# A change to a kernel

A Trainium2 kernel in Tile for eight cores. Each change is traced through the code before it is run; then its result is given, and at the end why.

## The inputs

From the reference program:

~~~python
kernel_name = 'mk_xattn_ffn_d1_seqx_r4_e6dd6f'
~~~

The reference program's inputs, by name, type and shape, before any split over the cores:

~~~text
x: bfloat16 [32, 128, 512]
ctx_2048: bfloat16 [32, 128, 512]
mask_Bx1xSxS_fk0: bfloat16 [32, 1, 128, 128]
L0_xattn_Wq: bfloat16 [512, 512]
L0_xattn_Wk: bfloat16 [512, 512]
L0_xattn_Wv: bfloat16 [512, 512]
L0_xattn_Wo: bfloat16 [512, 512]
L0_xattn_gate: bfloat16 [1, 32, 1, 1]
L0_ffn_router_w: bfloat16 [8, 512]
L0_ffn_w1: bfloat16 [8, 704, 512]
L0_ffn_w2: bfloat16 [8, 512, 352]
~~~

## The kernel

This version passes the check below.

~~~python
import numpy as np
from contextlib import ExitStack
from concourse import mybir
import concourse.bass as bass
from concourse.replica_groups import get_cc_xor_peer_info
BF = mybir.dt.bfloat16
F32 = mybir.dt.float32
ACT = mybir.ActivationFunctionType
ALU = mybir.AluOpType
AX = mybir.AxisListType
ENG = mybir.EngineType
GROUP = [list(range(8))]
ALLC = ("core_a", "core_b", "hbm")
MT = [(0, 128), (128, 128), (256, 96)]
def input_shard_spec():
    return {
        "x": (ALLC, None, None),
        "ctx_2048": (ALLC, None, None),
        "mask_Bx1xSxS_fk0": (ALLC, None, None, None),
        "L0_ffn_w1": (ALLC, None, None),
        "L0_ffn_w2": (ALLC, None, None),
    }
def _consts():
    inv = 1.0 / 10000.0 ** (np.arange(0, 16, 2, dtype=np.float32) / 16)
    f = np.outer(np.arange(128, dtype=np.float32), inv).astype(np.float32)
    c, s = np.cos(f), np.sin(f)
    cos = np.concatenate([c, c], -1)
    sin = np.concatenate([-s, s], -1)
    rope = np.stack([cos * 0.25, sin * 0.25, cos, sin], 1).astype(np.float32)
    ident = np.eye(128, dtype=np.float32)
    sel = np.zeros((8, 8, 128), np.float32)
    for e in range(8):
        sel[e, e] = 1.0
    return rope, ident, sel
def kernel(tc, ins, outs):
    nc = tc.nc
    x, ctx, mask = ins["x"], ins["ctx_2048"], ins["mask_Bx1xSxS_fk0"]
    out = outs[0]
    rope_np, ident_np, sel_np = _consts()
    rope_d = nc.inline_tensor(rope_np.reshape(128, 64), "rope_c")
    ident_d = nc.inline_tensor(ident_np, "ident_c")
    sel_d = nc.inline_tensor(sel_np.reshape(8, 1024), "sel_c")
    with ExitStack() as es:
        P1 = es.enter_context(tc.sbuf_pool(name="const", bufs=1))
        W3 = es.enter_context(tc.sbuf_pool(name="work3", bufs=4))
        ea = ExitStack()
        PA = ea.enter_context(tc.sbuf_pool(name="attn", bufs=1))
        WK = ea.enter_context(tc.sbuf_pool(name="work", bufs=2))
        WB = ea.enter_context(tc.sbuf_pool(name="workb", bufs=1))
        PSC = es.enter_context(tc.psum_pool(name="psc", bufs=4))
        PSO = es.enter_context(tc.psum_pool(name="pso", bufs=1))
        PSM = es.enter_context(tc.psum_pool(name="psm", bufs=2))
        def sc():
            return PSC.tile([128, 512], F32, name="sc")
        def pm():
            return PSM.tile([128, 512], F32, name="pm")
        def pmb():
            return PSM.tile([128, 1024], BF, name="pmb", tag="pm")
        epsb = P1.tile([128, 1], F32, name="epsb")
        nc.vector.memset(epsb[:], 1e-5)
        xs = PA.tile([128, 4, 512], BF, name="xs")
        cs = PA.tile([128, 4, 512], BF, name="cs")
        wq = PA.tile([128, 4, 512], BF, name="wq")
        wk = PA.tile([128, 4, 512], BF, name="wk")
        wv = PA.tile([128, 4, 512], BF, name="wv")
        wo = PA.tile([128, 4, 512], BF, name="wo")
        ident = P1.tile([128, 128], BF, name="ident")
        gt = PA.tile([128, 32], BF, name="gt")
        rope = PA.tile([128, 4, 16], F32, name="rope")
        ms = PA.tile([128, 4, 128], BF, name="ms")
        w1 = PA.tile([128, 6, 512], BF, name="w1")
        w2 = PA.tile([128, 4, 352], BF, name="w2")
        w1d, w2d = ins["L0_ffn_w1"], ins["L0_ffn_w2"]
        wr = lambda n: ins[n].rearrange("(k p) n -> p k n", p=128)
        nc.sync.dma_start(xs[:, 0, :], x[0, :, :])
        nc.gpsimd.dma_start(ident[:], ident_d[:])
        nc.scalar.dma_start(wq[:], wr("L0_xattn_Wq"))
        nc.sync.dma_start(cs[:, 0, :], ctx[0, :, :])
        nc.sync.dma_start(wk[:], wr("L0_xattn_Wk"))
        nc.sync.dma_start(rope[:].rearrange("p a b -> p (a b)"), rope_d[:])
        nc.scalar.dma_start(wv[:], wr("L0_xattn_Wv"))
        nc.sync.dma_start(gt[:], ins["L0_xattn_gate"].rearrange("o h a b -> o (h a b)").broadcast_to([128, 32]))
        nc.sync.dma_start(ms[:], mask.rearrange("b o q k -> q (b o) k"))
        for b in range(1, 4):
            nc.sync.dma_start(xs[:, b, :], x[b, :, :])
            nc.sync.dma_start(cs[:, b, :], ctx[b, :, :])
        for g in range(2):
            for m, (o, n) in enumerate(MT):
                nc.sync.dma_start(w1[:n, g * 3 + m, :], w1d[0, g * 352 + o : g * 352 + o + n, :])
        nc.scalar.dma_start(w2[:], w2d.rearrange("o (a p) i -> p (o a) i", p=128))
        nc.scalar.dma_start(wo[:], wr("L0_xattn_Wo"))
        sel = P1.tile([8, 8, 128], BF, name="sel")
        nc.gpsimd.dma_start(sel[:].rearrange("p a b -> p (a b)"), sel_d[:])
        rw = PA.tile([8, 512], BF, name="rw")
        nc.sync.dma_start(rw[:], ins["L0_ffn_router_w"][:, :])
        gts = PA.tile([128, 32], F32, name="gts")
        nc.scalar.activation(gts[:], gt[:], ACT.Tanh)
        nc.scalar.preload_act_table_set("natural_log_exp_and_others")
        NB = 3
        QA, KA, AKA, VA, AVA = [], [], [], [], []
        for i in range(NB):
            q = PA.tile([128, 32, 32], BF, name=f"qa{i}")
            nc.vector.memset(q[:], 0.0)
            nc.vector.memset(q[:, :, 16:17], 1.0)
            k = PA.tile([128, 32, 32], BF, name=f"ka{i}")
            nc.vector.memset(k[:], 0.0)
            ak = PA.tile([128, 32, 32], BF, name=f"aka{i}")
            nc.vector.memset(ak[:], 0.0)
            nc.vector.memset(ak[:, :, 17:19], 1.0)
            v = PA.tile([128, 32, 17], BF, name=f"va{i}")
            nc.gpsimd.memset(v[:], 1.0)
            av = PA.tile([128, 32, 17], BF, name=f"ava{i}")
            nc.gpsimd.memset(av[:], 1.0)
            QA.append(q); KA.append(k); AKA.append(ak); VA.append(v); AVA.append(av)
        x2 = P1.tile([128, 4, 512], F32, name="x2")
        h2T = P1.tile([128, 4, 512], BF, name="h2T")
        cwT = P1.tile([8, 512], BF, name="cwT")
        negM = PA.tile([128, 4], F32, name="negM")
        mk = PA.tile([128, 4], BF, name="mk")
        def layernorm(dst, src):
            st = WK.tile([128, 6], F32, name="st")
            nc.vector.bn_stats(st[:], src)
            mv = WK.tile([128, 2], F32, name="mv")
            nc.vector.bn_aggr(mv[:], st[:])
            rs = WK.tile([128, 1], F32, name="rs")
            nc.scalar.activation(rs[:], mv[:, 1:2], ACT.Ln, bias=epsb[:])
            nc.scalar.activation(rs[:], rs[:], ACT.Exp, scale=-0.5)
            nc.vector.tensor_scalar(dst, src, mv[:, 0:1], rs[:], ALU.subtract, ALU.mult)
        def transpose4(dst, src):
            pt = pmb()
            for k in range(4):
                nc.tensor.transpose(pt[:, k * 128 : k * 128 + 128], src[:, k * 128 : k * 128 + 128], ident[:])
            nc.scalar.copy(dst, pt[:, :512].rearrange("p (k t) -> p k t", k=4))
        def proj(xT, w):
            p = pm()
            for k in range(4):
                nc.tensor.matmul(p[:], xT[:, k, :], w[:, k, :], start=(k == 0), stop=(k == 3))
            return p
        def transpose8(dst, src):
            pt = pmb()
            for g in range(8):
                nc.tensor.transpose(pt[:, g * 128 : g * 128 + 128], src[:, g * 4 : g * 4 + 4, :].rearrange("p a b -> p (a b)"), ident[:])
            nc.vector.tensor_copy(dst, pt[:].rearrange("p (g t) -> p g t", g=8))
        def ropef(dst, p, c, s):
            qs = WK.tile([128, 32, 16], BF, name="qs")
            nc.scalar.copy(qs[:].rearrange("p h d -> p (h d)"), p[:])
            t1 = WK.tile([128, 32, 16], BF, name="t1")
            t2 = WK.tile([128, 32, 16], BF, name="t2")
            nc.gpsimd.tensor_tensor(t1[:], qs[:], rope[:, c : c + 1, :].broadcast_to([128, 32, 16]), ALU.mult)
            for hf in range(2):
                nc.gpsimd.tensor_tensor(
                    t2[:, :, hf * 8 : hf * 8 + 8], qs[:, :, (1 - hf) * 8 : (1 - hf) * 8 + 8],
                    rope[:, s : s + 1, hf * 8 : hf * 8 + 8].broadcast_to([128, 32, 8]), ALU.mult)
            nc.vector.tensor_tensor(dst, t1[:], t2[:], ALU.add)
        state = {}
        def masks():
            pt = pmb()
            for b in range(4):
                nc.tensor.transpose(pt[:, b * 128 : b * 128 + 128], ms[:, b, :], ident[:])
            nc.vector.tensor_reduce(mk[:], pt[:, :512].rearrange("p (b q) -> p b q", b=4), AX.X, ALU.max)
            nc.vector.tensor_reduce(negM[:], ms[:], AX.X, ALU.max)
            nc.vector.tensor_scalar(negM[:], negM[:], -1.0, None, ALU.mult)
        def front(b):
            i = b % NB
            h = WK.tile([128, 512], BF, name="h")
            layernorm(h[:], xs[:, b, :])
            hT = WK.tile([128, 4, 128], BF, name="hT")
            transpose4(hT[:], h)
            cT = WK.tile([128, 4, 128], BF, name="cT")
            transpose4(cT[:], cs[:, b, :])
            p = proj(hT, wq)
            ropef(QA[i][:, :, 0:16], p, 0, 1)
            p = proj(cT, wk)
            nc.scalar.copy(AKA[i][:, :, 0:16], p[:].rearrange("p (h d) -> p h d", d=16))
            KT = WK.tile([128, 2, 8, 128], BF, name="KT")
            QT = WK.tile([128, 8, 128], BF, name="QT")
            transpose8(KT[:, 1, :, :], AKA[i])
            p = proj(hT, wk)
            ropef(KA[i][:, :, 0:16], p, 2, 3)
            nc.vector.tensor_copy(KA[i][:, :, 16:17], mk[:, b : b + 1].unsqueeze(2).broadcast_to([128, 32, 1]))
            transpose8(QT[:], QA[i])
            p = proj(hT, wv)
            nc.scalar.copy(VA[i][:, :, 0:16], p[:].rearrange("p (h d) -> p h d", d=16))
            p = proj(cT, wv)
            nc.scalar.copy(AVA[i][:, :, 0:16], p[:].rearrange("p (h d) -> p h d", d=16))
            transpose8(KT[:, 0, :, :], KA[i])
            m = WK.tile([128, 32], F32, name="m")
            mr = m[:].rearrange("p (g j) -> p g j", j=4)
            for g4 in range(0, 8, 4):
                for j2 in range(0, 4, 2):
                    ts = [sc(), sc()]
                    for a in range(4):
                        for dj in range(2):
                            j = j2 + dj
                            nc.tensor.matmul(ts[dj][:, a * 128 : a * 128 + 128], QT[32 * j : 32 * j + 16, g4 + a, :],
                                             KT[32 * j : 32 * j + 16, 1, g4 + a, :], start=True, stop=True, skip_group_check=True)
                    for dj in range(2):
                        nc.vector.tensor_reduce(mr[:, g4 : g4 + 4, j2 + dj], ts[dj][:].rearrange("p (a k) -> p a k", a=4), AX.X, ALU.max)
            q = QA[i]
            hi = WK.tile([128, 32], BF, name="hi")
            nc.vector.tensor_scalar(hi[:], m[:], -1.0, None, ALU.mult)
            nc.vector.tensor_copy(q[:, :, 17], hi[:])
            nc.vector.scalar_tensor_tensor(q[:, :, 18], m[:], -1.0, hi[:], ALU.mult, ALU.subtract)
            QT2 = WK.tile([128, 8, 128], BF, name="QT2")
            transpose8(QT2[:], QA[i])
            state[b] = (KT, QT2)
        def back(b):
            i = b % NB
            KT, QT2 = state[b]
            att = WK.tile([128, 512], BF, name="att")
            for g4 in range(0, 8, 4):
                Os = []
                for s in range(2):
                    O = PSO.tile([128, 512], F32, name=f"O{s}")
                    Ov = O[:, : 16 * 17].rearrange("p (h d) -> p h d", d=17)
                    Os.append(Ov)
                    vv = (VA, AVA)[s][i]
                    kc = (17, 19)[s]
                    for j2 in range(0, 4, 2):
                        ts = [sc(), sc()]
                        for a in range(4):
                            for dj in range(2):
                                j = j2 + dj
                                nc.tensor.matmul(ts[dj][:, a * 128 : a * 128 + 128], KT[32 * j : 32 * j + kc, s, g4 + a, :],
                                                 QT2[32 * j : 32 * j + kc, g4 + a, :], start=True, stop=True, skip_group_check=True)
                        for dj in range(2):
                            j = j2 + dj
                            pT = W3.tile([128, 4, 128], BF, name="pT")
                            nc.scalar.activation(pT[:].rearrange("p a k -> p (a k)"), ts[dj][:], ACT.Exp,
                                                 bias=(negM[:, b : b + 1] if s == 0 else 0.0))
                            for a in range(4):
                                hd = (g4 + a) * 4 + j
                                nc.tensor.matmul(Ov[:, a * 4 + j, :], pT[:, a, :], vv[:, hd, :], start=True, stop=True, skip_group_check=True)
                rc = WK.tile([128, 2, 16, 1], F32, name="rc")
                for s in range(2):
                    nc.vector.reciprocal(rc[:, s], Os[s][:, :, 16:17])
                h0 = g4 * 4
                nc.vector.tensor_tensor(rc[:, 1, :, 0], rc[:, 1, :, 0], gts[:, h0 : h0 + 16], ALU.mult)
                o1 = WK.tile([128, 16, 16], F32, name="o1")
                o2 = WK.tile([128, 16, 16], F32, name="o2")
                nc.vector.tensor_tensor(o1[:], Os[0][:, :, 0:16], rc[:, 0].broadcast_to([128, 16, 16]), ALU.mult)
                nc.vector.tensor_tensor(o2[:], Os[1][:, :, 0:16], rc[:, 1].broadcast_to([128, 16, 16]), ALU.mult)
                nc.gpsimd.tensor_tensor(att[:, h0 * 16 : h0 * 16 + 256], o1[:].rearrange("p h d -> p (h d)"),
                                        o2[:].rearrange("p h d -> p (h d)"), ALU.add)
            aT = WK.tile([128, 4, 128], BF, name="aT")
            transpose4(aT[:], att)
            p = proj(aT, wo)
            nc.vector.tensor_tensor(x2[:, b, :], p[:], xs[:, b, :], ALU.add)
            h2 = WK.tile([128, 512], BF, name="h2")
            layernorm(h2[:], x2[:, b, :])
            tsl = slice(b * 128, b * 128 + 128)
            transpose4(h2T[:, :, tsl], h2)
            p = pm()
            for k in range(4):
                nc.tensor.matmul(p[:, :8], h2T[:, k, tsl], rT[:, k, :], start=(k == 0), stop=(k == 3))
            lg = WK.tile([128, 8], F32, name="lg")
            nc.vector.tensor_copy(lg[:], p[:, :8])
            tp = WK.tile([128, 8], F32, name="tp")
            nc.vector.max(tp[:], lg[:])
            nm = WK.tile([128, 1], F32, name="nm")
            nc.vector.tensor_scalar(nm[:], tp[:, 0:1], -1.0, None, ALU.mult)
            ex = WK.tile([128, 8], F32, name="ex")
            nc.scalar.activation(ex[:], lg[:], ACT.Exp, bias=nm[:])
            nc.vector.scalar_tensor_tensor(ex[:], lg[:], tp[:, 1:2], ex[:], ALU.is_ge, ALU.mult)
            sm = WK.tile([128, 1], F32, name="sm")
            nc.vector.tensor_reduce(sm[:], ex[:], AX.X, ALU.add)
            nc.vector.reciprocal(sm[:], sm[:])
            cw = WK.tile([128, 8], BF, name="cw")
            nc.vector.tensor_scalar(cw[:], ex[:], sm[:], None, ALU.mult)
            pt = pmb()
            nc.tensor.transpose(pt[:8, :128], cw[:], ident[:])
            nc.vector.tensor_copy(cwT[:, tsl], pt[:8, :128])
        mine = PA.tile([128, 4352], BF, name="mine")
        every = P1.tile([128, 8, 4352], BF, name="every")
        rT = PA.tile([128, 4, 8], BF, name="rT")
        def weights():
            w1t = mine[:, 0:2816].rearrange("p (k c) -> p k c", k=4)
            w2t = mine[:, 2816:4352].rearrange("p (m c) -> p m c", m=3)
            nc.vector.memset(w2t[96:128, 2, :], 0.0)
            for k in range(4):
                pt = pmb()
                c = 0
                for g in range(2):
                    for m, (o, n) in enumerate(MT):
                        nc.tensor.transpose(pt[:, c : c + n], w1[:n, g * 3 + m, k * 128 : k * 128 + 128], ident[:n, :n])
                        c += n
                nc.vector.tensor_copy(w1t[:, k, :], pt[:, :704])
            for m, (o, n) in enumerate(MT):
                pt = pmb()
                for a in range(4):
                    nc.tensor.transpose(pt[:n, a * 128 : a * 128 + 128], w2[:, a, o : o + n], ident[:])
                nc.vector.tensor_copy(w2t[:n, m, :], pt[:n, :512])
            with tc.collective(replica_groups=GROUP, shared_outs=[every[:]], sems=1) as cc:
                (recv,) = cc.sems
                cc.remote_dma_broadcast_einops(every[:], mine[:], remote_sem=recv, repeat="R p f -> S p R f")
                cc.wait_inc(recv, 16, acquire=[every[:]])
            pt = pmb()
            for k in range(4):
                nc.tensor.transpose(pt[:, k * 8 : k * 8 + 8], rw[:, k * 128 : k * 128 + 128], ident[:8, :8])
            nc.vector.tensor_copy(rT[:].rearrange("p k e -> p (k e)"), pt[:, :32])
        masks()
        front(0)
        weights()
        front(1)
        back(0)
        front(2)
        back(1)
        front(3)
        back(2)
        back(3)
        ea.close()
        PA = es.enter_context(tc.sbuf_pool(name="moe", bufs=1))
        WK = es.enter_context(tc.sbuf_pool(name="work2", bufs=2))
        acts = PA.tile([128, 24, 512], BF, name="acts")
        for e in range(8):
            ew1 = every[:, e, 0:2816].rearrange("p (k c) -> p k c", k=4)
            p = pm()
            nc.tensor.matmul(p[:], sel[:, e, :], cwT[:], start=True, stop=True)
            cb = WK.tile([128, 512], BF, name="cb")
            nc.scalar.copy(cb[:], p[:])
            for m, (o, n) in enumerate(MT):
                pg, pu = sc(), sc()
                for k in range(4):
                    nc.tensor.matmul(pg[:n, :], ew1[:, k, o : o + n], h2T[:, k, :], start=(k == 0), stop=(k == 3))
                for k in range(4):
                    nc.tensor.matmul(pu[:n, :], ew1[:, k, 352 + o : 352 + o + n], h2T[:, k, :], start=(k == 0), stop=(k == 3))
                sg = W3.tile([128, 512], BF, name="sg")
                nc.scalar.activation(sg[:n, :], pg[:n, :], ACT.Silu)
                tu = W3.tile([128, 512], BF, name="tu")
                nc.vector.tensor_tensor(tu[:n, :], sg[:n, :], pu[:n, :], ALU.mult)
                nc.vector.tensor_tensor(acts[:n, e * 3 + m, :], tu[:n, :], cb[:n, :], ALU.mult)
        ov = PA.tile([128, 4, 512], BF, name="ov")
        full = PA.tile([128, 4, 8, 512], BF, name="full")
        outv = out.rearrange("(r t) p n -> t p r n", r=8)
        with tc.collective(replica_groups=GROUP, shared_outs=[full[:]], sems=4) as cc:
            for t in range(4):
                p = pm()
                for e in range(8):
                    ew2 = every[:, e, 2816:4352].rearrange("p (m c) -> p m c", m=3)
                    for m, (o, n) in enumerate(MT):
                        nc.tensor.matmul(p[:], acts[:n, e * 3 + m, t * 128 : t * 128 + 128], ew2[:n, m, :],
                                         start=(e == 0 and m == 0), stop=(e == 7 and m == 2))
                nc.vector.tensor_tensor(ov[:, t, :], p[:], x2[:, t, :], ALU.add)
                send_chunk(tc, cc, t, full, ov, outv)
def send_chunk(tc, cc, t, full, ov, outv):
    nc = tc.nc
    for arm in tc.SwitchCoreId([ENG.Pool, ENG.SP], n=128):
        r = arm.logical % 8
        if r == 0:
            if t == 0:
                cc.wait_entry_barrier(synchronizes=[full[:]])
            total = 0
            for p in range(1, 8):
                pi = get_cc_xor_peer_info(arm.logical + p, p, node_id_4=arm.node_id_4)
                total += bin(pi.peer_dma_mask).count("1")
            cc.wait_inc(cc.sems[t], total, acquire=[full[:]])
            nc.sync.dma_start(outv[t, :, 0, :], ov[:, t, :])
            nc.sync.dma_start(outv[t, :, 1:8, :], full[:, t, 1:8, :])
        else:
            pi = get_cc_xor_peer_info(arm.logical, r, node_id_4=arm.node_id_4)
            cc.remote_dma(full[:, t, r, :], ov[:, t, :], remote_sem=cc.sems[t], pid=pi.peer_pid,
                          routing_id=pi.peer_routing_id, dma_engine_mask=pi.peer_dma_mask)
~~~

## The check

Each version is built for the chip and then run in the instruction-level simulator with its race detector on. The run must end, and the outputs must be finite and agree with the reference within bounds. A version can fail by a data race, a semaphore race, a deadlock, NaN or inf, wrong values, a read of memory that it has not written, or a refusal by the build. The simulator fills memory that was never written with NaN and refuses most reads of bytes that still belong to an earlier tile. Tile gives a tile its slot at its first write; tiles of one tag take their slots in the order in which the code first writes them, while other ready work may be reordered; a deadlock over slots is found when the kernel is built.

## Change 1, to the kernel above

~~~diff
--- before.py
+++ after.py
@@ -47,15 +47,14 @@
         PA = ea.enter_context(tc.sbuf_pool(name="attn", bufs=1))
         WK = ea.enter_context(tc.sbuf_pool(name="work", bufs=2))
         WB = ea.enter_context(tc.sbuf_pool(name="workb", bufs=1))
-        PSC = es.enter_context(tc.psum_pool(name="psc", bufs=4))
-        PSO = es.enter_context(tc.psum_pool(name="pso", bufs=1))
-        PSM = es.enter_context(tc.psum_pool(name="psm", bufs=2))
+        PSU = es.enter_context(tc.psum_pool(name="psu", bufs=6))
+        PSO = es.enter_context(tc.psum_pool(name="pso", bufs=2))
         def sc():
-            return PSC.tile([128, 512], F32, name="sc")
+            return PSU.tile([128, 512], F32, name="sc", tag="u")
         def pm():
-            return PSM.tile([128, 512], F32, name="pm")
+            return PSU.tile([128, 512], F32, name="pm", tag="u")
         def pmb():
-            return PSM.tile([128, 1024], BF, name="pmb", tag="pm")
+            return PSU.tile([128, 1024], BF, name="pmb", tag="u")
         epsb = P1.tile([128, 1], F32, name="epsb")
         nc.vector.memset(epsb[:], 1e-5)
         xs = PA.tile([128, 4, 512], BF, name="xs")
@@ -96,7 +95,7 @@
         gts = PA.tile([128, 32], F32, name="gts")
         nc.scalar.activation(gts[:], gt[:], ACT.Tanh)
         nc.scalar.preload_act_table_set("natural_log_exp_and_others")
-        NB = 3
+        NB = 2
         QA, KA, AKA, VA, AVA = [], [], [], [], []
         for i in range(NB):
             q = PA.tile([128, 32, 32], BF, name=f"qa{i}")
@@ -117,42 +116,48 @@
         cwT = P1.tile([8, 512], BF, name="cwT")
         negM = PA.tile([128, 4], F32, name="negM")
         mk = PA.tile([128, 4], BF, name="mk")
-        def layernorm(dst, src):
+        rcs = PA.tile([128, 4, 4, 2, 8], F32, name="rcs")
+        def rstd(mv, n):
+            rs = WK.tile([128, n], F32, name=f"rs{n}")
+            nc.scalar.activation(rs[:], mv[:, :, 1], ACT.Ln, bias=epsb[:])
+            nc.scalar.activation(rs[:], rs[:], ACT.Exp, scale=-0.5)
+            return rs
+        def stats(mv, i, src):
             st = WK.tile([128, 6], F32, name="st")
             nc.vector.bn_stats(st[:], src)
-            mv = WK.tile([128, 2], F32, name="mv")
-            nc.vector.bn_aggr(mv[:], st[:])
-            rs = WK.tile([128, 1], F32, name="rs")
-            nc.scalar.activation(rs[:], mv[:, 1:2], ACT.Ln, bias=epsb[:])
-            nc.scalar.activation(rs[:], rs[:], ACT.Exp, scale=-0.5)
-            nc.vector.tensor_scalar(dst, src, mv[:, 0:1], rs[:], ALU.subtract, ALU.mult)
-        def transpose4(dst, src):
+            nc.vector.bn_aggr(mv[:, i, :], st[:])
+        def norm(dst, src, mv, rs, i):
+            nc.vector.tensor_scalar(dst, src, mv[:, i, 0:1], rs[:, i : i + 1], ALU.subtract, ALU.mult)
+        def transpose4(dst, src, eng):
             pt = pmb()
             for k in range(4):
                 nc.tensor.transpose(pt[:, k * 128 : k * 128 + 128], src[:, k * 128 : k * 128 + 128], ident[:])
-            nc.scalar.copy(dst, pt[:, :512].rearrange("p (k t) -> p k t", k=4))
+            v = pt[:, :512].rearrange("p (k t) -> p k t", k=4)
+            if eng == "act":
+                nc.scalar.copy(dst, v)
+            else:
+                nc.vector.tensor_copy(dst, v)
         def proj(xT, w):
             p = pm()
             for k in range(4):
                 nc.tensor.matmul(p[:], xT[:, k, :], w[:, k, :], start=(k == 0), stop=(k == 3))
             return p
-        def transpose8(dst, src):
+        def transposeG(dst, src, g0, g1):
             pt = pmb()
-            for g in range(8):
-                nc.tensor.transpose(pt[:, g * 128 : g * 128 + 128], src[:, g * 4 : g * 4 + 4, :].rearrange("p a b -> p (a b)"), ident[:])
-            nc.vector.tensor_copy(dst, pt[:].rearrange("p (g t) -> p g t", g=8))
-        def ropef(dst, p, c, s):
+            for g in range(g0, g1):
+                nc.tensor.transpose(pt[:, (g - g0) * 128 : (g - g0) * 128 + 128], src[:, g * 4 : g * 4 + 4, :].rearrange("p a b -> p (a b)"), ident[:])
+            nc.vector.tensor_copy(dst, pt[:, : (g1 - g0) * 128].rearrange("p (g t) -> p g t", t=128))
+        def rope_mul(p, c, s):
             qs = WK.tile([128, 32, 16], BF, name="qs")
             nc.scalar.copy(qs[:].rearrange("p h d -> p (h d)"), p[:])
             t1 = WK.tile([128, 32, 16], BF, name="t1")
             t2 = WK.tile([128, 32, 16], BF, name="t2")
-            nc.gpsimd.tensor_tensor(t1[:], qs[:], rope[:, c : c + 1, :].broadcast_to([128, 32, 16]), ALU.mult)
             for hf in range(2):
                 nc.gpsimd.tensor_tensor(
                     t2[:, :, hf * 8 : hf * 8 + 8], qs[:, :, (1 - hf) * 8 : (1 - hf) * 8 + 8],
                     rope[:, s : s + 1, hf * 8 : hf * 8 + 8].broadcast_to([128, 32, 8]), ALU.mult)
-            nc.vector.tensor_tensor(dst, t1[:], t2[:], ALU.add)
-        state = {}
+            nc.gpsimd.tensor_tensor(t1[:], qs[:], rope[:, c : c + 1, :].broadcast_to([128, 32, 16]), ALU.mult)
+            return t1, t2
         def masks():
             pt = pmb()
             for b in range(4):
@@ -160,96 +165,160 @@
             nc.vector.tensor_reduce(mk[:], pt[:, :512].rearrange("p (b q) -> p b q", b=4), AX.X, ALU.max)
             nc.vector.tensor_reduce(negM[:], ms[:], AX.X, ALU.max)
             nc.vector.tensor_scalar(negM[:], negM[:], -1.0, None, ALU.mult)
+        state = {}
+        hs = PA.tile([128, 4, 512], BF, name="hs")
+        def ln1(b0, b1):
+            n = b1 - b0
+            mv = WK.tile([128, n, 2], F32, name=f"mv{n}")
+            for i in range(n):
+                stats(mv, i, xs[:, b0 + i, :])
+            rs = rstd(mv, n)
+            for i in range(n):
+                norm(hs[:, b0 + i, :], xs[:, b0 + i, :], mv, rs, i)
         def front(b):
             i = b % NB
-            h = WK.tile([128, 512], BF, name="h")
-            layernorm(h[:], xs[:, b, :])
+            Q, K, AK = QA[i], KA[i], AKA[i]
             hT = WK.tile([128, 4, 128], BF, name="hT")
-            transpose4(hT[:], h)
             cT = WK.tile([128, 4, 128], BF, name="cT")
-            transpose4(cT[:], cs[:, b, :])
-            p = proj(hT, wq)
-            ropef(QA[i][:, :, 0:16], p, 0, 1)
-            p = proj(cT, wk)
-            nc.scalar.copy(AKA[i][:, :, 0:16], p[:].rearrange("p (h d) -> p h d", d=16))
             KT = WK.tile([128, 2, 8, 128], BF, name="KT")
             QT = WK.tile([128, 8, 128], BF, name="QT")
-            transpose8(KT[:, 1, :, :], AKA[i])
+            QT2 = WK.tile([128, 8, 128], BF, name="QT2")
+            m = WK.tile([128, 8, 4], F32, name="m")
+            hi = WK.tile([128, 32], BF, name="hi")
+            state[b] = (KT, QT, QT2)
+            transpose4(hT[:], hs[:, b, :], "act")
+            yield
+            p = proj(hT, wq)
+            tq = rope_mul(p, 0, 1)
+            yield
+            transpose4(cT[:], cs[:, b, :], "dve")
+            yield
             p = proj(hT, wk)
-            ropef(KA[i][:, :, 0:16], p, 2, 3)
-            nc.vector.tensor_copy(KA[i][:, :, 16:17], mk[:, b : b + 1].unsqueeze(2).broadcast_to([128, 32, 1]))
-            transpose8(QT[:], QA[i])
+            tk = rope_mul(p, 2, 3)
+            yield
+            p = proj(cT, wk)
+            nc.scalar.copy(AK[:, :, 0:16], p[:].rearrange("p (h d) -> p h d", d=16))
+            yield
+            nc.vector.tensor_tensor(Q[:, :, 0:16], tq[0][:], tq[1][:], ALU.add)
             p = proj(hT, wv)
             nc.scalar.copy(VA[i][:, :, 0:16], p[:].rearrange("p (h d) -> p h d", d=16))
+            yield
+            transposeG(KT[:, 1, :, :], AK, 0, 8)
+            yield
+            transposeG(QT[:], Q, 0, 8)
+            yield
+            def smax(g4, j2):
+                ts = [sc(), sc()]
+                for a in range(4):
+                    for dj in range(2):
+                        j = j2 + dj
+                        nc.tensor.matmul(ts[dj][:, a * 128 : a * 128 + 128], QT[32 * j : 32 * j + 16, g4 + a, :],
+                                         KT[32 * j : 32 * j + 16, 1, g4 + a, :], start=True, stop=True, skip_group_check=True)
+                for dj in range(2):
+                    nc.vector.tensor_reduce(m[:, g4 : g4 + 4, j2 + dj], ts[dj][:].rearrange("p (a k) -> p a k", a=4), AX.X, ALU.max)
+            def mslots(h0):
+                mm = m[:].rearrange("p g j -> p (g j)")[:, h0 : h0 + 16]
+                hh = hi[:, h0 : h0 + 16]
+                nc.vector.tensor_scalar(hh, mm, -1.0, None, ALU.mult)
+                nc.vector.tensor_copy(Q[:, h0 : h0 + 16, 17], hh)
+                nc.vector.scalar_tensor_tensor(Q[:, h0 : h0 + 16, 18], mm, -1.0, hh, ALU.mult, ALU.subtract)
+            smax(0, 0)
+            yield
             p = proj(cT, wv)
             nc.scalar.copy(AVA[i][:, :, 0:16], p[:].rearrange("p (h d) -> p h d", d=16))
-            transpose8(KT[:, 0, :, :], KA[i])
-            m = WK.tile([128, 32], F32, name="m")
-            mr = m[:].rearrange("p (g j) -> p g j", j=4)
-            for g4 in range(0, 8, 4):
-                for j2 in range(0, 4, 2):
-                    ts = [sc(), sc()]
-                    for a in range(4):
-                        for dj in range(2):
-                            j = j2 + dj
-                            nc.tensor.matmul(ts[dj][:, a * 128 : a * 128 + 128], QT[32 * j : 32 * j + 16, g4 + a, :],
-                                             KT[32 * j : 32 * j + 16, 1, g4 + a, :], start=True, stop=True, skip_group_check=True)
-                    for dj in range(2):
-                        nc.vector.tensor_reduce(mr[:, g4 : g4 + 4, j2 + dj], ts[dj][:].rearrange("p (a k) -> p a k", a=4), AX.X, ALU.max)
-            q = QA[i]
-            hi = WK.tile([128, 32], BF, name="hi")
-            nc.vector.tensor_scalar(hi[:], m[:], -1.0, None, ALU.mult)
-            nc.vector.tensor_copy(q[:, :, 17], hi[:])
-            nc.vector.scalar_tensor_tensor(q[:, :, 18], m[:], -1.0, hi[:], ALU.mult, ALU.subtract)
-            QT2 = WK.tile([128, 8, 128], BF, name="QT2")
-            transpose8(QT2[:], QA[i])
-            state[b] = (KT, QT2)
+            yield
+            smax(0, 2)
+            mslots(0)
+            yield
+            nc.vector.tensor_tensor(K[:, :, 0:16], tk[0][:], tk[1][:], ALU.add)
+            nc.vector.tensor_copy(K[:, :, 16:17], mk[:, b : b + 1].unsqueeze(2).broadcast_to([128, 32, 1]))
+            transposeG(KT[:, 0, :, :], K, 0, 8)
+            yield
+            smax(4, 0)
+            yield
+            transposeG(QT2[:, 0:4, :], Q, 0, 4)
+            yield
+            smax(4, 2)
+            mslots(16)
+            yield
+            transposeG(QT2[:, 4:8, :], Q, 4, 8)
+            yield
+        atts = {}
         def back(b):
             i = b % NB
-            KT, QT2 = state[b]
+            KT, QT, QT2 = state[b]
             att = WK.tile([128, 512], BF, name="att")
-            for g4 in range(0, 8, 4):
-                Os = []
+            atts[b] = att
+            def scores(u, s):
+                ts = [sc(), sc()]
+                kc = (17, 19)[s]
+                qq = (QT, QT2)[s]
+                for a in range(2):
+                    for jj in range(2):
+                        for k in range(2):
+                            j = 2 * k + jj
+                            g = 2 * u + a
+                            c = (a * 2 + jj) * 128
+                            nc.tensor.matmul(ts[k][:, c : c + 128], KT[32 * j : 32 * j + kc, s, g, :],
+                                             qq[32 * j : 32 * j + kc, g, :], start=True, stop=True, skip_group_check=True)
+                ps = []
+                for k in range(2):
+                    pT = W3.tile([128, 4, 128], BF, name="pT")
+                    nc.scalar.activation(pT[:].rearrange("p a k -> p (a k)"), ts[k][:], ACT.Exp,
+                                         bias=(negM[:, b : b + 1] if s == 0 else 0.0))
+                    ps.append(pT)
+                return ps
+            def av(O, u, s, ps):
+                vv = (VA, AVA)[s][i]
+                for k in range(2):
+                    for a in range(2):
+                        for jj in range(2):
+                            l = a * 4 + 2 * k + jj
+                            nc.tensor.matmul(O[:, s, l, :], ps[k][:, a * 2 + jj, :], vv[:, u * 8 + l, :],
+                                             start=True, stop=True, skip_group_check=True)
+            def finish(O, u):
+                h0 = u * 8
+                rc = rcs[:, b, u, :, :]
+                nc.vector.reciprocal(rc, O[:, :, :, 16])
+                nc.vector.tensor_tensor(rc[:, 1, :], rc[:, 1, :], gts[:, h0 : h0 + 8], ALU.mult)
+                o1 = WK.tile([128, 2, 8, 16], F32, name="o1")
+                nc.vector.tensor_tensor(o1[:], O[:, :, :, 0:16], rc.unsqueeze(3).broadcast_to([128, 2, 8, 16]), ALU.mult)
+                nc.gpsimd.tensor_tensor(att[:, h0 * 16 : h0 * 16 + 128], o1[:, 0].rearrange("p h d -> p (h d)"),
+                                        o1[:, 1].rearrange("p h d -> p (h d)"), ALU.add)
+            prev = None
+            O = None
+            for u in range(4):
                 for s in range(2):
-                    O = PSO.tile([128, 512], F32, name=f"O{s}")
-                    Ov = O[:, : 16 * 17].rearrange("p (h d) -> p h d", d=17)
-                    Os.append(Ov)
-                    vv = (VA, AVA)[s][i]
-                    kc = (17, 19)[s]
-                    for j2 in range(0, 4, 2):
-                        ts = [sc(), sc()]
-                        for a in range(4):
-                            for dj in range(2):
-                                j = j2 + dj
-                                nc.tensor.matmul(ts[dj][:, a * 128 : a * 128 + 128], KT[32 * j : 32 * j + kc, s, g4 + a, :],
-                                                 QT2[32 * j : 32 * j + kc, g4 + a, :], start=True, stop=True, skip_group_check=True)
-                        for dj in range(2):
-                            j = j2 + dj
-                            pT = W3.tile([128, 4, 128], BF, name="pT")
-                            nc.scalar.activation(pT[:].rearrange("p a k -> p (a k)"), ts[dj][:], ACT.Exp,
-                                                 bias=(negM[:, b : b + 1] if s == 0 else 0.0))
-                            for a in range(4):
-                                hd = (g4 + a) * 4 + j
-                                nc.tensor.matmul(Ov[:, a * 4 + j, :], pT[:, a, :], vv[:, hd, :], start=True, stop=True, skip_group_check=True)
-                rc = WK.tile([128, 2, 16, 1], F32, name="rc")
-                for s in range(2):
-                    nc.vector.reciprocal(rc[:, s], Os[s][:, :, 16:17])
-                h0 = g4 * 4
-                nc.vector.tensor_tensor(rc[:, 1, :, 0], rc[:, 1, :, 0], gts[:, h0 : h0 + 16], ALU.mult)
-                o1 = WK.tile([128, 16, 16], F32, name="o1")
-                o2 = WK.tile([128, 16, 16], F32, name="o2")
-                nc.vector.tensor_tensor(o1[:], Os[0][:, :, 0:16], rc[:, 0].broadcast_to([128, 16, 16]), ALU.mult)
-                nc.vector.tensor_tensor(o2[:], Os[1][:, :, 0:16], rc[:, 1].broadcast_to([128, 16, 16]), ALU.mult)
-                nc.gpsimd.tensor_tensor(att[:, h0 * 16 : h0 * 16 + 256], o1[:].rearrange("p h d -> p (h d)"),
-                                        o2[:].rearrange("p h d -> p (h d)"), ALU.add)
+                    ps = scores(u, s)
+                    yield
+                    if prev is not None:
+                        av(*prev)
+                        if prev[2] == 1:
+                            finish(prev[0], prev[1])
+                    if s == 0:
+                        Ot = PSO.tile([128, 512], F32, name="O")
+                        O = Ot[:, :272].rearrange("p (s h d) -> p s h d", s=2, d=17)
+                    prev = (O, u, s, ps)
+            yield
+            av(*prev)
+            finish(prev[0], prev[1])
+        def tail(b):
+            att = atts[b]
             aT = WK.tile([128, 4, 128], BF, name="aT")
-            transpose4(aT[:], att)
+            transpose4(aT[:], att, "act")
+            yield
             p = proj(aT, wo)
             nc.vector.tensor_tensor(x2[:, b, :], p[:], xs[:, b, :], ALU.add)
+            mv = WK.tile([128, 1, 2], F32, name="mv1")
+            stats(mv, 0, x2[:, b, :])
+            rs = rstd(mv, 1)
+            yield
             h2 = WK.tile([128, 512], BF, name="h2")
-            layernorm(h2[:], x2[:, b, :])
+            norm(h2[:], x2[:, b, :], mv, rs, 0)
+            yield
             tsl = slice(b * 128, b * 128 + 128)
-            transpose4(h2T[:, :, tsl], h2)
+            transpose4(h2T[:, :, tsl], h2, "act")
+            yield
             p = pm()
             for k in range(4):
                 nc.tensor.matmul(p[:, :8], h2T[:, k, tsl], rT[:, k, :], start=(k == 0), stop=(k == 3))
@@ -261,15 +330,27 @@
             nc.vector.tensor_scalar(nm[:], tp[:, 0:1], -1.0, None, ALU.mult)
             ex = WK.tile([128, 8], F32, name="ex")
             nc.scalar.activation(ex[:], lg[:], ACT.Exp, bias=nm[:])
+            yield
             nc.vector.scalar_tensor_tensor(ex[:], lg[:], tp[:, 1:2], ex[:], ALU.is_ge, ALU.mult)
             sm = WK.tile([128, 1], F32, name="sm")
             nc.vector.tensor_reduce(sm[:], ex[:], AX.X, ALU.add)
             nc.vector.reciprocal(sm[:], sm[:])
             cw = WK.tile([128, 8], BF, name="cw")
             nc.vector.tensor_scalar(cw[:], ex[:], sm[:], None, ALU.mult)
+            yield
             pt = pmb()
             nc.tensor.transpose(pt[:8, :128], cw[:], ident[:])
             nc.vector.tensor_copy(cwT[:, tsl], pt[:8, :128])
+            yield
+        def run(*gens):
+            gens = [[g, n, 0] for g, n in gens]
+            while gens:
+                g = min(gens, key=lambda t: (t[2] + 0.5) / t[1])
+                try:
+                    next(g[0])
+                    g[2] += 1
+                except StopIteration:
+                    gens.remove(g)
         mine = PA.tile([128, 4352], BF, name="mine")
         every = P1.tile([128, 8, 4352], BF, name="every")
         rT = PA.tile([128, 4, 8], BF, name="rT")
@@ -298,16 +379,17 @@
             for k in range(4):
                 nc.tensor.transpose(pt[:, k * 8 : k * 8 + 8], rw[:, k * 128 : k * 128 + 128], ident[:8, :8])
             nc.vector.tensor_copy(rT[:].rearrange("p k e -> p (k e)"), pt[:, :32])
+        NF, NBK, NT = 16, 9, 6
+        ln1(0, 1)
         masks()
-        front(0)
+        run((front(0), NF))
         weights()
-        front(1)
-        back(0)
-        front(2)
-        back(1)
-        front(3)
-        back(2)
-        back(3)
+        ln1(1, 4)
+        run((front(1), NF), (back(0), NBK))
+        run((front(2), NF), (back(1), NBK), (tail(0), NT))
+        run((front(3), NF), (back(2), NBK), (tail(1), NT))
+        run((back(3), NBK), (tail(2), NT))
+        run((tail(3), NT))
         ea.close()
         PA = es.enter_context(tc.sbuf_pool(name="moe", bufs=1))
         WK = es.enter_context(tc.sbuf_pool(name="work2", bufs=2))
~~~

### Trace

1. The diff, hunk by hunk.
 - Pools: `psc` (4), `pso` (1) and `psm` (2) become `psu` (6, shared tag "u") and `pso` (2).
 - `NB` goes 3 to 2, so `QA`, `KA`, `AKA`, `VA`, `AVA` have two copies.
 - New `rcs` [128,4,4,2,8]; `layernorm` is split into `stats`, `rstd`, `norm`; `transpose4` gains an engine; `transposeG` takes a group range; `rope_mul` returns `t1`, `t2`.
 - New `hs`, `ln1`; `front` becomes a generator with `smax` and `mslots`.
 - `back` becomes a generator: units of 8 heads, new bank layout in `scores`, one `O` tile for both s.
 - `tail` is split from `back`; `run` interleaves; the driver order changes.

2. PSUM space. Before: 4 `sc`, `O0` and `O1` at one each, 2 `pm`, which is 8 banks. After: 6 + 2 = 8. Each tile is 2 KiB ([128,512] F32 or [128,1024] BF), so one bank each. It fits.

3. Can tag "u" deadlock? In code order a `proj`, transpose or `smax` tile is read by the next lines before any yield. `scores` takes two and its `Exp` reads both before its yield. At most two are live at a point in code order, against six. `Exp` also needs `pT` slots: `scores(0,0)` takes 2, `scores(0,1)` takes 2 (4 of 4), then `av(0,0)` frees 2 before `scores(1,0)`. `O`: unit 0 is freed by `finish`, and unit 1 has the second slot. No cycle.

4. `NB = 2`. In the run of `front(2)` with `back(1)`, front writes index 0 and back reads `VA[1]`, `AVA[1]`. `back(0)` was emitted in full in the run before. `front(3)` writes index 1 with `back(2)` on 0. `KT`, `QT`, `QT2` have 2 bufs: KT(2) takes KT(0)'s slot after `back(0)`. `att` has 2: att(2) replaces att(0), whose reader `tail(0)` ran beside `back(1)`. No live tile is displaced.

5. Interleave and names. `state[b]` is set at the first `next` of `front(b)`, and `back(b)` starts a run later. `atts[b]` is read by `tail(b)` a run later. `rT` is written in `weights()` before `tail(0)`. `hs` row 0 is written by `ln1(0, 1)`, rows 1..3 by `ln1(1, 4)` before `front(1)`. Tags `mv1` and `rs1` are shared by `ln1(0, 1)` and `tail` with equal shapes. Every name has its writer.

6. Does s=0 reading `QT` instead of `QT2` change values? `kc` is 17, so rows 0..16: q in 0..15 and the 1.0 of `q[:, :, 16:17]`, against k and `mk`. Columns 17 and 18, stale from batch b-2 when `QT` is made, are outside rows 0..16; `smax` uses rows 0..15 only. For s=1, `QT2` rows 17 and 18 come from `mslots(0)` before groups 0..3 and `mslots(16)` before groups 4..7. `m[:, 0:4, :]` flattens to heads 0..15, filled by `smax(0,0)` and `smax(0,2)`. The values agree.

7. Head indices in `back`. With u=1, a=1, k=1, jj=0: j=2, g=3, c=256, pT index 2. `av` has l = 4+2+0 = 6, head 14 = 3*4+2. This matches. Last: u=3, a=1, k=1, jj=1 gives g=7, j=3, head 31. `O` columns: 2*8*17 = 272, all written for l 0..7 and both s before `finish`, which runs after s=1.

8. `finish` operands. `O[:, :, :, 0:16]` has strides 136, 17, 1 and 136 = 8*17. `rc` is [128,2,8], broadcast over 16, in SBUF, so only one tensor input comes from PSUM. The GpSimd add reads `o1` in SBUF. `h0 = u * 8` gives gate columns 0..31 in total. Legal on these counts.

9. SBUF: `hs` adds 4096 B and `rcs` 1024 B; dropping one copy frees 3*2048 + 2*1088 = 8320 B, plus the `h` and `o2` tags. The footprint does not grow.

10. The bank layout in `scores`. Which row tiles write which bank? Operands start at partition `32 * j` with at most 19 rows, so head j uses row tile j. The destination is `ts[k][:, c : c + 128]` with `j = 2 * k + jj`. First trips, u=0, a=0:
 - jj=0, k=0: j=0 into `ts[0]`, columns 0..127.
 - jj=0, k=1: j=2 into `ts[1]`, columns 0..127.
 - jj=1, k=0: j=1 into `ts[0]`, columns 128..255.
 - jj=1, k=1: j=3 into `ts[1]`, columns 128..255.
 Then a=1 puts j=0 and j=1 into `ts[0]` at columns 256 and 384. So `ts[0]` takes row tiles 0 and 1, and `ts[1]` takes 2 and 3. The code removed had `ts[dj]` with `j = j2 + dj`: one row tile per bank. The kept `smax` still does that.

11. Does anything order j=0 and j=1? The columns are disjoint, so there is no data dependence, and both are TensorE instructions. The Trainium skill's tensor-engine page says matmuls in different row groups run concurrently, starting about 4 ns apart; N=128 streams for about 53 ns or more. Only one matmul (j=2) lies between, itself concurrent. The order of ends given there is no protection, since the two streams overlap.

12. Is the overlap an error with disjoint columns? The Trainium skill's PSUM page says that different row tiles may not access one PSUM bank at the same time, that software must synchronise them, and that two TensorE writes from different row tiles of one tiling mode into one bank and quadrant raise the collision error (at four or more fp32 columns per matmul; here 128). Output partitions are 0..127 for both, so every quadrant is shared. Tile gives two TensorE instructions queue order only and leaves exactly this case to the author. No wait stands between them.

13. Do the other matmuls have the same trouble? `av` uses all 128 rows. `proj` and the [128]-row transposes use the whole array. The rw transposes, the `sel` matmul and the cw transpose each keep one row range per bank. `smax`: `ts[0]` has j=j2 only and `ts[1]` has j2+1 only. Reuse of a "u" slot by another tile follows the release of its reader. Only `scores` is at fault.

14. Weighing: indices, values, lifetimes, slots and space close. The fault left is in `scores`: matmuls of row tiles 0 and 1 (and 2 and 3) write one bank with nothing ordering them, from the first call in `back(0)` and on every later one. The writes of row tiles 0 and 1 have one matmul between them in the PE stream on every schedule that keeps the emitted order. The printed lines do not show how the simulator models the overlap, which leaves some chance of a pass. The forecast is a PSUM bank conflict, reported as a race.

Verdict before the run: it fails with a data race (chance of passing: 14 in 100).

### Result

The version failed with a data race.

~~~text
concourse.bass_interp.WorkerRaceCondition: Worker process crashed during simulation: 1 (exit code 1), 2 (exit code 1), 3 (exit code 1), 4 (exit code 1), 5 (exit code 1), 6 (exit code 1), 7 (exit code 1), 8 (exit code 1)
Worker 1 raised bass_rust.PsumBankConflict: PSUM bank conflict (core 0): PE WRITE(sc_461) and the earlier PE WRITE(sc_461) both use PSUM bank 0, partitions 0-31, and nothing orders them: the earlier instruction is PE instruction #282 and engine PE is only synchronized with PE instructions through #240. PSUM collision: two Tensor Engine matmuls from different row tiles (stationary operands at SBUF partitions 0 and 32, tiling mode 32x128) write the same PSUM bank quadrant (partitions 0-127 and 0-127) without ordering. The PE array runs different row tiles of one tiling mode concurrently; on trn2 [cut]
Prior Instruction I-463 :  PE Matmult wait:S[DVE_88]>=56 out=[dt.float32@sc_461_set:[[512, 128], [1, 128]]] in=[dt.bfloat16@QT_212_set:[[1024, 17], [1, 128]], dt.bfloat16@KT_211_set:[[2048, 17], [1, 128]]] start_tensor_calc=True stop_tensor_calc=True tile_size=(32, 128) tile_position=(0, 0) ldweights=False  layer=timed_kernel
Current Instruction I-465 :  PE Matmult out=[dt.float32@sc_461_set+128:[[512, 128], [1, 128]]] in=[dt.bfloat16@QT_212_set+32768:[[1024, 17], [1, 128]], dt.bfloat16@KT_211_set+65536:[[2048, 17], [1, 128]]] start_tensor_calc=True stop_tensor_calc=True tile_size=(32, 128) tile_position=(32, 0) ldweights=False  layer=timed_kernel
Prior Instruction Traceback:
File "kernel.py", line 388, in kernel
run((front(1), NF), (back(0), NBK))
File "kernel.py", line 350, in run
next(g[0])
File "kernel.py", line 292, in back
ps = scores(u, s)
File "kernel.py", line 262, in scores
nc.ten
~~~

## Trying a fix

Steps 10 to 12 found this fault. I-463 (QT_212, row 0) and I-465 (row 32) are j=0 and j=1, both writing sc_461 on partitions 0-127. The fault is `j = 2 * k + jj`. Units of four groups by two row tiles give each bank one row tile.

~~~diff
--- before.py
+++ after.py
@@ -257,6 +257,6 @@
                     for jj in range(2):
                         for k in range(2):
-                            j = 2 * k + jj
-                            g = 2 * u + a
+                            j = 2 * (u % 2) + k
+                            g = (u // 2) * 4 + a * 2 + jj
                             c = (a * 2 + jj) * 128
                             nc.tensor.matmul(ts[k][:, c : c + 128], KT[32 * j : 32 * j + kc, s, g, :],
@@ -274,16 +274,20 @@
                     for a in range(2):
                         for jj in range(2):
-                            l = a * 4 + 2 * k + jj
-                            nc.tensor.matmul(O[:, s, l, :], ps[k][:, a * 2 + jj, :], vv[:, u * 8 + l, :],
+                            l = a * 4 + 2 * jj + k
+                            hd = (u // 2) * 16 + (a * 2 + jj) * 4 + 2 * (u % 2) + k
+                            nc.tensor.matmul(O[:, s, l, :], ps[k][:, a * 2 + jj, :], vv[:, hd, :],
                                              start=True, stop=True, skip_group_check=True)
             def finish(O, u):
-                h0 = u * 8
+                g0 = (u // 2) * 4
+                j0 = (u % 2) * 2
                 rc = rcs[:, b, u, :, :]
                 nc.vector.reciprocal(rc, O[:, :, :, 16])
-                nc.vector.tensor_tensor(rc[:, 1, :], rc[:, 1, :], gts[:, h0 : h0 + 8], ALU.mult)
+                r1 = rc[:, 1, :].rearrange("p (g j) -> p g j", j=2)
+                nc.vector.tensor_tensor(r1, r1, gts[:].rearrange("p (g j) -> p g j", j=4)[:, g0 : g0 + 4, j0 : j0 + 2], ALU.mult)
                 o1 = WK.tile([128, 2, 8, 16], F32, name="o1")
                 nc.vector.tensor_tensor(o1[:], O[:, :, :, 0:16], rc.unsqueeze(3).broadcast_to([128, 2, 8, 16]), ALU.mult)
-                nc.gpsimd.tensor_tensor(att[:, h0 * 16 : h0 * 16 + 128], o1[:, 0].rearrange("p h d -> p (h d)"),
-                                        o1[:, 1].rearrange("p h d -> p (h d)"), ALU.add)
+                nc.gpsimd.tensor_tensor(att[:].rearrange("p (g c) -> p g c", c=64)[:, g0 : g0 + 4, j0 * 16 : j0 * 16 + 32],
+                                        o1[:, 0].rearrange("p (g j) d -> p g (j d)", j=2),
+                                        o1[:, 1].rearrange("p (g j) d -> p g (j d)", j=2), ALU.add)
             prev = None
             O = None
~~~

Each `ts[k]` now takes only row tile `2 * (u % 2) + k`, as in `smax`. Slot counts, `Exp` calls and PSUM space are unchanged. The new risk is the head order: a unit's heads are pairs four apart, so `vv`, `gts` and `att` must follow. The four units cover heads 0 to 31 once, and `att` gets runs of 32 columns. A refused view or a fault hidden by the first remains possible, but the patch should pass. Chance of passing: 85 in 100.

The patched version passed the check.

The pass confirms that one row tile per bank ends the conflict, and that the new head order agrees over `vv`, `gts` and `att`; no hunk was tested alone, and the patched version was not run on a chip. The patch cures the fault with no added order. It gives up eight consecutive heads per unit: `att` is written in four runs of 32 columns instead of one of 128. Pools, `Exp` count and interleave stay.

## Why change 1 failed

The deciding rule, on the Trainium skill's PSUM page, is that matmuls of different row tiles of one tiling mode may not write one bank quadrant unordered, whatever their columns. Two TensorE instructions get only queue order. The original kernel was protected by `ts[dj]` with `j = j2 + dj`, one row tile per bank.

The fault is real on a chip too: the skill's PSUM page reports error 1004 for such writes at four or more fp32 columns per matmul, and here there are 128 (this kernel not run on a chip).

The trace in hindsight. Steps 10 to 12 decided it, and they hold. The result settles the doubt in step 14 about whether the simulator models the overlap. Step 9 omits names: `WK` also gains `mv3` and `rs3`, tags of `ln1(1, 4)`; they are tens of bytes, against 2*1024 freed for `o2` and 2*1024 for `h`, so its conclusion stands. Step 13 does not list the `w1` transposes or the matmuls of `acts[:n, ...]` with `ew2[:n, m, :]`, which put 128-row and 96-row operands into one bank; the change leaves them alone, and they passed in the original kernel and in the patched version. The patched version keeps the pools, `NB = 2`, the interleave and the lifetimes that steps 2 to 5 closed.

To carry over. When matmuls with operands at partitions 32j are regrouped over PSUM tiles, list the row tile of every write into each bank: two row tiles of one tiling mode in one bank quadrant need ordering even when their columns are disjoint.
